# A change to a kernel

A Trainium2 kernel in raw Bass. Each change is traced through the code before it is run; then its result is given, and at the end why.

## The inputs

From the reference program:

~~~python
kernel_name = 'mk_flamingo_gated_d2_seqx_r8_96cc16'
~~~

The reference program's inputs, by name, type and shape:

~~~text
x: float32 [32, 64, 128]
ctx_1024: float32 [32, 64, 128]
mask_BxS2_bk0: bool [32, 64]
g_xattn: float32 [2]
g_ffn: float32 [2]
L0_xattn_ln_x_w: float32 [128]
L0_xattn_ln_x_b: float32 [128]
L0_xattn_ln_l_w: float32 [128]
L0_xattn_ln_l_b: float32 [128]
L0_xattn_Wq: float32 [128, 512]
L0_xattn_Wkv: float32 [128, 1024]
L0_xattn_q_scale: float32 [64]
L0_xattn_k_scale: float32 [64]
L0_xattn_Wo: float32 [512, 128]
L0_xattn_ln_o_w: float32 [128]
L0_xattn_ln_o_b: float32 [128]
L0_ffn_gate_w: float32 [16, 128]
L0_ffn_Wg: float32 [16, 256, 128]
L0_ffn_Wu: float32 [16, 256, 128]
L0_ffn_Wd: float32 [16, 128, 256]
L0_ffn_Ws_g: float32 [256, 128]
L0_ffn_Ws_u: float32 [256, 128]
L0_ffn_Ws_d: float32 [128, 256]
L1_xattn_wq_w: float32 [128, 128]
L1_xattn_wq_b: float32 [128]
L1_xattn_wk_w: float32 [128, 128]
L1_xattn_wk_b: float32 [128]
L1_xattn_wv_w: float32 [128, 128]
L1_xattn_wv_b: float32 [128]
L1_xattn_wo_w: float32 [128, 128]
L1_xattn_wo_b: float32 [128]
L1_ffn_w1: float32 [512, 128]
L1_ffn_b1: float32 [512]
L1_ffn_w2: float32 [128, 512]
L1_ffn_b2: float32 [128]
L1_ffn_gamma: float32 [128]
L1_ffn_beta: float32 [128]
~~~

## The kernel

This version passes the check below. Parts that the changes do not touch are left out, as marked.

~~~python
from contextlib import ExitStack
import concourse.bass as bass
from concourse import mybir
ALU = mybir.AluOpType
ACT = mybir.ActivationFunctionType
AX = mybir.AxisListType
F32 = mybir.dt.float32
BF16 = mybir.dt.bfloat16
U8 = mybir.dt.uint8
U32 = mybir.dt.uint32
P = 128
def wait(eng, sem, count):
    if isinstance(count, int) and count <= 0:
        return
    eng.wait_ge(sem, count)
class Steps:
    def __init__(self, eng, sem, base=0):
        self.eng, self.sem, self.base, self.n = eng, sem, base, 0
# ... lines 19 to 22 left out
def turns(eng, tiles, turn, first, last):
# ... lines 24 to 32 left out
def exists(t, tiles):
    return not isinstance(t, int) or 0 <= t < tiles
def next_norm(nc, v, ph, name):
    xs, moments, eps_row, neghalf = (v[n] for n in "xs moments eps_row neghalf".split())
    stats, mv, spare = (
        ph.enter_context(nc.sbuf_tensor(f"{name}_n{n}", [P, 2, k], F32)) for n, k in (("st", 6), ("mv", 2), ("sp", 1)))
    stats_ready, mv_ready, var_ready = (
        ph.enter_context(nc.semaphore(f"{name}_{n}")) for n in ("stats_ready", "mv_ready", "var_ready"))
# ... lines 41 to 55 left out
def build(nc, x, ctx, mask, g_xattn, g_ffn, ln_x_w, ln_x_b, ln_l_w, ln_l_b, Wq, Wkv, q_scale, k_scale, Wo,
          ln_o_w, ln_o_b, gate_w, Wg, Wu, Wd, Ws_g, Ws_u, Ws_d, wq_w, wq_b, wk_w, wk_b, wv_w, wv_b,
          wo_w, wo_b, w1, b1, w2, b2, gamma, beta, out):
    B, S, D = x.shape
    NT = B * S // P
    E = Wg.shape[0]
    CAP = S * 2 // E
    FE = Wg.shape[1]
    INNER = Wq.shape[1]
    DH0 = q_scale.shape[0]
    H0 = INNER // DH0
    HP = H0 // 2
# ... lines 68 to 74 stand in the diff
    with ExitStack() as whole:
        def sb(name, shape, dt=F32, at=whole):
            return at.enter_context(nc.sbuf_tensor(name, shape, dt))
        def sem(name, at=whole):
            return at.enter_context(nc.semaphore(name))
# ... lines 80 to 84 left out
        ident = sb("ident", [P, P])
# ... lines 86 to 89 left out
        cols = sb("cols", [P, 12])
        rows = sb("rows", [P, 6, D])
# ... lines 92 to 101 stand in the diff
        w1_t = sb("w1_t", [P, FF], BF16)
        w2_t = sb("w2_t", [P, FF // P, P], BF16)
        wmean = sb("wmean", [P, 2])
        wa_in = sem("wa_in")
        late_in = sem("late_in")
        LATE = 16 * 18
        FIRST_TILES = 2
        nat = sb("nat", [P, 6, P])
        nat_c = sb("nat_c", [P, 4, P])
        nat_g = sb("nat_g", [E, P])
# ... lines 112 to 118 stand in the diff
                sem(n, ph) for n in ("s_const", "s_dve", "s_gate", "s_stats", "s_pool"))
            tokrow = sb("tokrow", [P, P], at=ph)
            tmp = sb("tmp", [P, P], at=ph)
            tmp2 = sb("tmp2", [P, 2, NT, 4], at=ph)
# ... lines 123 to 128 stand in the diff
                    n = NT // 4
# ... lines 130 to 139 stand in the diff
                    n = NT // 4
# ... lines 141 to 153 stand in the diff
            def _(pool):
                pc = Steps(pool, s_pool)
                pc(nc.gpsimd.memset(ident[:], 0.0))
                pc(nc.gpsimd.affine_select(out=ident[:], in_=ident[:], compare_op=ALU.not_equal, fill=1.0,
# ... lines 158 to 164 stand in the diff
                    for a in range(2):
                        pool.dma_start(cols[a * DH0:(a + 1) * DH0, i:i + 1],
                                       v.rearrange("(d o) -> d o", o=1)).then_inc(cols_in, 16)
                pool.wait_ge(s_stats, 1)
                nc.gpsimd.tensor_tensor(moments[:, :, 0:FIRST_TILES, 1], moments[:, :, 0:FIRST_TILES, 1],
                                        neghalf[:, 0:2 * FIRST_TILES].rearrange("p (a t) -> p a t", a=2), ALU.pow)
            @block.vector
            def _(dve):
                d = Steps(dve, s_dve)
# ... lines 174 to 180 stand in the diff
                nc.vector.tensor_tensor(tmp[:], ident[:], tokrow[:], ALU.mult)
                d(nc.vector.tensor_reduce(tmp3[:], ident[:].rearrange("p (h e) -> p h e", e=8), AX.X, ALU.add))
                nc.vector.tensor_reduce(tokid[:], tmp[:], AX.X, ALU.add)
                d(nc.vector.tensor_reduce(quad[:], tmp3[:].rearrange("p (g h) -> p h g", h=4), AX.X, ALU.add))
# ... lines 185 to 195 left out
                nc.vector.tensor_scalar(moments[:, :, :, 0], m_sum, 0.5, None, ALU.mult)
                d(nc.vector.scalar_tensor_tensor(m_dif, m_dif, 0.25, m_dif, ALU.mult, ALU.mult))
# ... lines 198 to 203 stand in the diff
                dve.wait_ge(rows_in, 32)
                nc.vector.tensor_scalar(rows[:, 0:2, :], rows[:, 0:2, :], gates[:, 0:1], None, ALU.mult)
        attention_0(nc, locals())
        with ExitStack() as moe:
# ... lines 208 to 212 left out
            w_in = (sem("w_in0", moe), sem("w_in1", moe))
            routing(nc, locals())
            experts(nc, locals())
            combine(nc, locals())
        attention_1(nc, locals())
# ... lines 218 to 230 stand in the diff
        def pb(name):
            return ph.enter_context(nc.psum_tensor("a0_" + name, [P, 512], F32))
        def sem(name):
            return ph.enter_context(nc.semaphore("a0_" + name))
        xn = sb("xn", [P, 2, 2, D])
        kvT = sb("kvT", [P, 2, 4 * S])
        sq = sb("sq", [P, 2, INNER])
        ssq = sb("ssq", [P, 2, 3, H0])
# ... lines 239 to 272 stand in the diff
                sp.dma_start(nat[:, 2 * i:2 * i + 2, :], w.rearrange("(c p) d -> p c d", p=P)).then_inc(late_in, 16)
            sp.dma_start(nat[:, 4:6, :], Ws_d.rearrange("d (c f) -> d c f", f=P)).then_inc(late_in, 16)
# ... lines 275 to 279 left out
            for i, v in enumerate((wq_b, wk_b, wv_b)):
                sp.dma_start(cols[:, 5 + i:6 + i], v.rearrange("(d o) -> d o", o=1)).then_inc(late_in, 16)
            for i, v in enumerate((wo_b, b2, gamma, beta)):
                sp.dma_start(rows[:, 2 + i, :], v.rearrange("(o d) -> o d", o=1).to_broadcast([P, D])).then_inc(late_in, 16)
            sp.dma_start(b1row[:], b1.rearrange("(o d) -> o d", o=1).to_broadcast([P, FF])).then_inc(late_in, 16)
        FIRST, LAST = -1, NT + 1
        @block.gpsimd
        def _(pool):
            nc.gpsimd.tensor_tensor(moments[:, :, FIRST_TILES:NT, 1], moments[:, :, FIRST_TILES:NT, 1],
                                    neghalf[:, 0:2 * (NT - FIRST_TILES)].rearrange("p (a t) -> p a t", a=2),
                                    ALU.pow).then_inc(norms_ready, 1)
            def inverse_norm(t, tp, i):
# ... lines 292 to 297 stand in the diff
                nc.gpsimd.tensor_tensor(yr[:, tp, :], ymv[:, tp, 1:2], neghalf[:, 0:1], ALU.pow).then_inc(y_rstd, 1)
# ... lines 299 to 304 stand in the diff
                if exists(s, NT):
                    inverse_norm(s, sp, 2)
                if exists(s - 2, NT):
                    inverse_root(pool, s - 2)
# ... lines 309 to 418 stand in the diff
            def affine(t, tp):
                act.wait_ge(xT_done, t + 1)
# ... lines 421 to 483 stand in the diff
                    values(s, sp, 0)
                if back:
# ... lines 486 to 496 stand in the diff
            def normalise(t, tp):
                wait(dve, xT_done, t - 1)
                nc.vector.tensor_scalar(xn[:, tp, 0, :], cs[:, t, :], moments[:, 0, t, 0:1], moments[:, 0, t, 1:2],
# ... lines 500 to 505 stand in the diff
                nc.vector.tensor_reduce(ssq[:, tp, i, :], sq[:, (3 * tp + i) % 2, :].rearrange("p (h d) -> p h d", h=H0),
                                        AX.X, ALU.add).then_inc(reduced, 1)
# ... lines 508 to 547 stand in the diff
                dve.wait_ge(y_rstd, t + 1)
                dve.wait_ge(xb_ready, t + 1)
                nc.vector.scalar_tensor_tensor(xs[:, t, :], yw[:, tp, :], yr[:, tp, :], xb[:, tp, :],
                                               ALU.mult, ALU.add).then_inc(x_new, 1)
# ... lines 552 to 593 stand in the diff
    x_tok, sel_w, xnT_all = (v[n] for n in "x_tok sel_w xnT_all".split())
    NT, D, S, E, CAP, EPS = (v[n] for n in "NT D S E CAP EPS".split())
    nat, nat_c, nat_g, nat_1, nat_2, ws_t, w_c, w1_t, w2_t = (
        v[n] for n in "nat nat_c nat_g nat_1 nat_2 ws_t w_c w1_t w2_t".split())
    wmean, gates, rows, late_in, LATE, FF, MAGIC = (v[n] for n in "wmean gates rows late_in LATE FF MAGIC".split())
    QT = 4
    HT = P // E
    with ExitStack() as ph, nc.Block() as block:
        def sb(name, shape, dt=F32):
            return ph.enter_context(nc.sbuf_tensor("r_" + name, shape, dt))
        def pb(name):
            return ph.enter_context(nc.psum_tensor("r_" + name, [P, 512], F32))
        def sem(name):
            return ph.enter_context(nc.semaphore("r_" + name))
        xn = sb("xn", [P, NT, D])
        ex = sb("ex", [P, NT, E])
        mx = sb("mx", [P, NT])
# ... lines 611 to 632 left out
            sem(n) for n in ("xn_ready", "xT_done", "xT_ready", "logits_done",
                             "shifted", "exp_done", "soft", "sc_ready", "scT_done", "scT_ready", "choice",
                             "spread_ready", "index_done", "sel_ready", "sel_w_ready", "gathered", "taken", "w_turned",
                             "w_out", "wsum_ready", "wmean_done", "tern_ready", "tern_turned", "tern_out", "tern_chain"))
# ... lines 637 to 807 left out
def experts(nc, v):
    ident, x_tok, eo_T, w_nat, w_in = (v[n] for n in "ident x_tok eo_T w_nat w_in".split())
    NT, E, CAP, B = (v[n] for n in "NT E CAP B".split())
    N = B * CAP
    with ExitStack() as ph, nc.Block() as block:
        def sb(name, shape, dt=F32):
            return ph.enter_context(nc.sbuf_tensor("e_" + name, shape, dt))
        def pb(name):
            return ph.enter_context(nc.psum_tensor("e_" + name, [P, 512], F32))
        def sem(name):
            return ph.enter_context(nc.semaphore("e_" + name))
# ... lines 819 to 823 left out
        turned, wT_gu, wT_d, gate_done, up_done, act_done, h_ready, down_done, out_ready = (
            sem(n) for n in ("turned", "wT_gu", "wT_d", "gate_done", "up_done", "act_done", "h_ready", "down_done",
                             "out_ready"))
        FIRST, LAST = -1, E
# ... lines 828 to 836 left out
        def _(pe):
            def turn_over(e, ep):
# ... lines 839 to 886 left out
            def turn(s, sp):
                if exists(s, E):
                    gelu(s, sp)
                if exists(s + 1, E):
                    front(s + 1, 1 - sp)
            turns(act, E, turn, FIRST, LAST)
        @block.vector
        def _(dve):
# ... lines 895 to 903 left out
            def back(e, ep):
# ... lines 905 to 915 left out
def combine(nc, v):
    xs, ident, gates, ws_t = (v[n] for n in "xs ident gates ws_t".split())
    eo_T, sel_w, xnT_all = (v[n] for n in "eo_T sel_w xnT_all".split())
    NT, D, S, E, CAP = (v[n] for n in "NT D S E CAP".split())
    with ExitStack() as ph, nc.Block() as block:
        def sb(name, shape, dt=F32):
            return ph.enter_context(nc.sbuf_tensor("c_" + name, shape, dt))
        def pb(name):
            return ph.enter_context(nc.psum_tensor("c_" + name, [P, 512], F32))
        def sem(name):
            return ph.enter_context(nc.semaphore("c_" + name))
        staged = sb("staged", [P, 2, 3, P])
        turned = sb("turned", [P, 2, 3, P])
# ... lines 929 to 933 left out
        stage_ready, weights_ready, turn_done, turn_ready, up_done, act_done, h_ready, y_done, x_new = (
# ... lines 935 to 941 left out
            def turn(s, sp):
                if exists(s + 1, NT):
                    stage(s + 1, 1 - sp)
                if exists(s - 2, NT):
                    inverse_root(pool, s - 2)
# ... lines 947 to 972 left out
            def turn(s, sp):
                if exists(s, NT):
                    front(s, sp)
                if exists(s - 1, NT):
                    back(s - 1, 1 - sp)
# ... lines 978 to 990 left out
            def turn(s, sp):
                if exists(s + 1, NT):
                    stage_weights(s + 1, 1 - sp)
                if exists(s, NT):
                    front(s, sp)
# ... lines 996 to 1020 left out
    xs, cs, moments, neghalf, ident, quad = (
        v[n] for n in "xs cs moments neghalf ident quad".split())
    cols, rows, w_c = (v[n] for n in "cols rows w_c".split())
    NT, D, S, EPS = (v[n] for n in "NT D S EPS".split())
    G, DH = 4, 8
    HP = 2 * G
    with ExitStack() as ph, nc.Block() as block:
        def sb(name, shape, dt=F32):
            return ph.enter_context(nc.sbuf_tensor("a1_" + name, shape, dt))
        def pb(name, shape=(P, 512)):
            return ph.enter_context(nc.psum_tensor("a1_" + name, list(shape), F32))
        def sem(name):
            return ph.enter_context(nc.semaphore("a1_" + name))
        xn = sb("xn", [P, 2, 2, D])
# ... lines 1035 to 1039 left out
        mx = sb("mx", [P, 2, G, 4])
        pr = sb("pr", [P, 2, 4 * G, S])
        prT = sb("prT", [P, 2, HP // 2, P])
        rs = sb("rs", [P, 2, 4 * G])
        att = sb("att", [P, 2, D])
        oT = sb("oT", [P, 2, 2 * S])
        xb = sb("xb", [P, 2, D])
        p_s = pb("s", (P, G, 512))
        p_T, p_qv, p_pT, p_o = (pb(n) for n in "T qv pT o".split())
# ... lines 1049 to 1052 left out
            sem(n) for n in ("zeroed", "c_ready", "xn_ready", "turned",
                             "turned_out", "qkv_done", "q_ready", "k4_ready", "v_ready", "scored", "maxed",
                             "shifted", "exped", "pT_done", "prT_ready", "mixed", "inverse", "att_ready", "aT_done",
                             "oT_ready", "y_done", "xb_ready", "x_new"))
        row_stats, row_moments, keep_moments, inverse_root = next_norm(nc, v, ph, "a1")
        FIRST, LAST = -2, NT + 1
# ... lines 1059 to 1121 left out
            def att_T(t, tp):
                pe.wait_ge(att_ready, t + 1)
                nc.tensor.transpose(p_o[:, 320:320 + P], att[:, tp, :], ident[:]).then_inc(aT_done, 1)
            def out_proj(t, tp):
                pe.wait_ge(oT_ready, t + 1)
                nc.tensor.matmul(p_o[:, 0:D], oT[:, tp, :], w_c[:, 3, :], start=True, stop=True).then_inc(y_done, 1)
# ... lines 1128 to 1170 left out
            def exp(t, tp):
                act.wait_ge(shifted, t + 1)
                flat = pr[:, tp].rearrange("p h s -> p (h s)")
                nc.scalar.activation(flat, flat, ACT.Exp).then_inc(exped, 1)
            def probs_out(t, b):
                act.wait_ge(pT_done, 2 * t + b + 1)
                wait(act, mixed, 2 * (t - 1) + b + 1)
                nc.scalar.copy(prT[:, b].rearrange("p i k -> p (i k)"), p_pT[:]).then_inc(prT_ready, 1)
            def att_out(t, tp):
                act.wait_ge(aT_done, t + 1)
                wait(act, y_done, t)
                nc.scalar.activation(oT[:, tp, :], p_o[:, 320:320 + P], ACT.Identity, bias=cols[:, 7:8]).then_inc(oT_ready, 1)
# ... lines 1183 to 1223 left out
            def shift(t, tp):
                dve.wait_ge(maxed, t + 1)
                wait(dve, pT_done, 2 * (t - 1))
                nc.vector.tensor_tensor(pr[:, tp].rearrange("p (g h) s -> p g h s", g=G), s4,
                                        mx[:, tp].unsqueeze(3).to_broadcast([P, G, 4, S]),
                                        ALU.subtract).then_inc(shifted, 1)
# ... lines 1230 to 1269 left out
    gates, rows, b1row, w1_t, w2_t, wmean = (v[n] for n in "gates rows b1row w1_t w2_t wmean".split())
    NT, D, FF, EPS, MAGIC = (v[n] for n in "NT D FF EPS MAGIC".split())
# ... lines 1272 to 1274 left out
        def sb(name, shape, dt=F32):
            return ph.enter_context(nc.sbuf_tensor("f_" + name, shape, dt))
        def pb(name, dt=F32, n=512):
            return ph.enter_context(nc.psum_tensor("f_" + name, [P, n], dt))
        def sem(name):
            return ph.enter_context(nc.semaphore("f_" + name))
# ... lines 1281 to 1300 left out
        FIRST, LAST = -1, NP + 1
# ... lines 1302 to 1309 left out
            def turn(s, sp):
                if exists(s, NP):
                    wait(pool, x_new, s - 1)
                    for i in range(2):
                        last = nc.gpsimd.tensor_tensor(xb[:, sp, i, :], xs[:, 2 * s + i, :], rows[:, 3, :], ALU.add)
                    last.then_inc(xb_ready, 1)
# ... lines 1316 to 1318 left out
            def turn_over(t, tp):
                pe.wait_ge(hq_ready, t + 1)
                wait(pe, aT_ready, t)
                for i in range(2):
                    last = nc.tensor.transpose(p_a[:, i * P:(i + 1) * P], hq[:, tp, i, :], identb[:])
                last.then_inc(aT_done, 1)
# ... lines 1325 to 1504 left out
~~~

## The check

Each version is built for the chip and then run in the instruction-level simulator with its race detector on. The run must end, and the outputs must be finite and agree with the reference within bounds. A version can fail by a data race, a semaphore race, a deadlock, NaN or inf, wrong values, a read of memory that it has not written, or a refusal by the build. The simulator fills memory that was never written with NaN and refuses most reads of bytes that still belong to an earlier tile.

## Change 1, to the kernel above

~~~diff
--- before.py
+++ after.py
@@ -68,7 +68,6 @@
     FF = w1.shape[0]
     EPS = 1e-5
     MAGIC = 1.5 * 2.0 ** 23
-    NEG = -1e30
     x_tiles = x.rearrange("b s d -> (b s) d").rearrange("(t p) d -> p t d", p=P)
     c_tiles = ctx.rearrange("b s d -> (b s) d").rearrange("(t p) d -> p t d", p=P)
     o_tiles = out.rearrange("b s d -> (b s) d").rearrange("(t p) d -> p t d", p=P)
@@ -92,10 +91,9 @@
         b1row = sb("b1row", [P, FF])
         wq_a = sb("wq_a", [P, INNER])
         wkv_a = sb("wkv_a", [P, 2 * INNER])
-        wo_a = sb("wo_a", [P, HP // 2, 2, D])
-        maskrow = sb("maskrow", [1, B, S], U8)
-        maskbias = sb("maskbias", [1, NT, 4, S], BF16)
-        ones = sb("ones", [1, P], BF16)
+        wo_a = sb("wo_a", [P, HP, D])
+        masked = sb("masked", [P, B, S], U8)
+        maskcol = sb("maskcol", [P, B])
         gw_t = sb("gw_t", [P, E])
         ws_t = sb("ws_t", [P, 6, P])
         w_c = sb("w_c", [P, 4, P])
@@ -112,7 +110,8 @@
         nat_1 = sb("nat_1", [P, FF // P, P])
         nat_2 = sb("nat_2", [P, FF])
         with ExitStack() as ph, nc.Block() as block:
-            rows_in, cols_in, gates_in, mask_in = (sem(n, ph) for n in ("rows_in", "cols_in", "gates_in", "mask_in"))
+            rows_in, cols_in, gates_in, mask_in, maskcol_in = (
+                sem(n, ph) for n in ("rows_in", "cols_in", "gates_in", "mask_in", "maskcol_in"))
             x_in = [sem(f"x_in{c}", ph) for c in range(4)]
             c_in = [sem(f"c_in{c}", ph) for c in range(4)]
             s_const, s_dve, s_gate, s_stats, s_pool = (
@@ -123,6 +122,8 @@
             stats = sb("stats", [P, 2, NT, 6], at=ph)
             tmp3 = sb("tmp3", [P, P // 8], at=ph)
             gin = sb("gin", [P, 4], at=ph)
+            maskrep = sb("maskrep", [P, B, S], U8, at=ph)
+            maskraw = sb("maskraw", [P, B // 2], U8, at=ph)
             @block.sync
             def _(sp):
                 for c in range(4):
@@ -130,10 +131,7 @@
                     sp.dma_start(xs[:, c * n:(c + 1) * n, :], x_tiles[:, c * n:(c + 1) * n, :]).then_inc(x_in[c], 16)
                 sp.dma_start(wq_a[:], Wq).then_inc(wa_in, 16)
                 sp.dma_start(wkv_a[:], Wkv).then_inc(wa_in, 16)
-                for a in range(2):
-                    for j in range(HP // 2):
-                        src = Wo.rearrange("(j a h d) n -> j a d h n", j=HP // 2, a=2, h=2)[j, a]
-                        sp.dma_start(wo_a[a * DH0:(a + 1) * DH0, j], src).then_inc(wa_in, 16)
+                sp.dma_start(wo_a[:], Wo.rearrange("(j p) n -> p j n", p=P)).then_inc(wa_in, 16)
             @block.scalar
             def _(act):
                 for c in range(4):
@@ -141,13 +139,11 @@
                     act.dma_start(cs[:, c * n:(c + 1) * n, :], c_tiles[:, c * n:(c + 1) * n, :]).then_inc(c_in[c], 16)
                 for i, v in enumerate((g_xattn, g_ffn)):
                     act.dma_start(gin[:, 2 * i:2 * i + 2], v.rearrange("(o d) -> o d", o=1).to_broadcast([P, 2])).then_inc(gates_in, 16)
+                for b in range(2):
+                    act.dma_start(maskraw[b * S:(b + 1) * S, :], mask.rearrange("(t b) s -> b s t", b=2)[b],
+                                  allow_slow_non_contiguous=True).then_inc(maskcol_in, 16)
                 for i, v in enumerate((ln_o_w, ln_o_b)):
                     act.dma_start(rows[:, i, :], v.rearrange("(o d) -> o d", o=1).to_broadcast([P, D])).then_inc(rows_in, 16)
-                act.wait_ge(mask_in, 16)
-                nc.scalar.activation(maskbias[:, :, 0:4:3, :], maskrow[:].rearrange("o (t b) s -> o t b s", b=2),
-                                     ACT.Copy, scale=-NEG, bias=NEG)
-                nc.scalar.activation(maskbias[:, :, 1:3, :], maskrow[:].rearrange("o (t b) s -> o t b s", b=2),
-                                     ACT.Copy, scale=0.0)
                 act.wait_ge(gates_in, 32)
                 nc.scalar.activation(gates[:], gin[:], ACT.Tanh).then_inc(s_gate, 1)
             @block.gpsimd
@@ -158,7 +154,7 @@
                                            base=0, pattern=[[-1, P]], channel_multiplier=1))
                 nc.gpsimd.iota(tokrow[:], pattern=[[0, 2], [1, S]], base=0, channel_multiplier=0,
                                allow_small_or_imprecise_dtypes=True).then_inc(s_const, 1)
-                pool.dma_start(maskrow[:], mask.rearrange("(o b) s -> o b s", o=1)).then_inc(mask_in, 16)
+                pool.dma_start(maskrep[:], mask.rearrange("(o b) s -> o b s", o=1).to_broadcast([P, B, S])).then_inc(mask_in, 16)
                 for i, v in enumerate((ln_x_w, ln_x_b, ln_l_w, ln_l_b)):
                     pool.dma_start(cols[:, i:i + 1], v.rearrange("(d o) -> d o", o=1)).then_inc(cols_in, 16)
                 for i, v in ((8, q_scale), (9, k_scale)):
@@ -174,7 +170,7 @@
                 nc.vector.memset(neghalf[:], -0.5)
                 nc.vector.memset(eps_row[:, 0:1], 0.0)
                 nc.vector.memset(eps_row[:, 1:2], EPS)
-                nc.vector.memset(ones[:], 1.0)
+                d(nc.vector.memset(maskcol[:], 1.0))
                 dve.wait_ge(s_pool, 2)
                 dve.wait_ge(s_const, 1)
                 nc.vector.tensor_copy(identb[:], ident[:])
@@ -198,6 +194,11 @@
                 d(nc.vector.scalar_tensor_tensor(var, var, 1.0 / D, m_dif, ALU.mult, ALU.add))
                 nc.vector.tensor_scalar(moments[:, 0, :, 1], var[:, 0], EPS, None, ALU.add)
                 nc.vector.tensor_scalar(moments[:, 1, :, 1], var[:, 1], 1.0 + EPS, EPS * EPS, ALU.mult, ALU.add).then_inc(s_stats, 1)
+                dve.wait_ge(mask_in, 16)
+                dve.wait_ge(maskcol_in, 32)
+                nc.vector.tensor_scalar(masked[:], maskrep[:], 0, None, ALU.is_equal)
+                for b in range(2):
+                    nc.vector.tensor_copy(maskcol[b * S:(b + 1) * S, b:B:2], maskraw[b * S:(b + 1) * S, :])
                 dve.wait_ge(cols_in, 16 * 8)
                 nc.vector.scalar_tensor_tensor(cols[:, 4:5], cols[:, 8:9], 8.0, cols[:, 9:10], ALU.mult, ALU.mult)
                 dve.wait_ge(s_gate, 1)
@@ -218,13 +219,14 @@
         ffn_1(nc, locals(), o_tiles)
 def attention_0(nc, v):
     xs, cs, moments, neghalf, ident = (v[n] for n in "xs cs moments neghalf ident".split())
-    cols, rows, wq_a, wkv_a, wo_a, maskbias, ones = (
-        v[n] for n in "cols rows wq_a wkv_a wo_a maskbias ones".split())
+    cols, rows, wq_a, wkv_a, wo_a, masked, maskcol = (
+        v[n] for n in "cols rows wq_a wkv_a wo_a masked maskcol".split())
     NT, D, S, INNER, H0, HP, DH0, EPS, FF = (v[n] for n in "NT D S INNER H0 HP DH0 EPS FF".split())
     FIRST_TILES, late_in, nat, nat_c, nat_g, nat_1, nat_2, b1row = (
         v[n] for n in "FIRST_TILES late_in nat nat_c nat_g nat_1 nat_2 b1row".split())
     Ws_g, Ws_u, Ws_d, gate_w, wq_w, wk_w, wv_w, wo_w, w1, w2, wq_b, wk_b, wv_b, wo_b, b1, b2, gamma, beta = (
         v[n] for n in "Ws_g Ws_u Ws_d gate_w wq_w wk_w wv_w wo_w w1 w2 wq_b wk_b wv_b wo_b b1 b2 gamma beta".split())
+    W = DH0 + 1
     with ExitStack() as ph, nc.Block() as block:
         def sb(name, shape, dt=F32):
             return ph.enter_context(nc.sbuf_tensor("a0_" + name, shape, dt))
@@ -239,34 +241,36 @@
         rn = sb("rn", [P, 2, 3, H0])
         qn = sb("qn", [P, 2, INNER])
         kn = sb("kn", [P, 2, INNER])
-        qbd = sb("qbd", [P, 2, 2, HP, 2, S])
+        qT = sb("qT", [P, 2, HP, P])
         kT = sb("kT", [P, 2, 2, HP, P])
-        vaug = sb("vaug", [P, 2, 2, H0, DH0 + 1])
+        vaug = sb("vaug", [P, 2, 2, H0, W])
         mx = sb("mx", [P, 2, HP])
         pr = sb("pr", [P, 2, HP, P])
         prT = sb("prT", [P, 2, HP, P])
         rsum = sb("rsum", [P, 2, HP])
-        att = sb("att", [P, 2, HP, DH0])
-        attT = sb("attT", [P, 2, HP // 2, 2, 2, S])
+        att = sb("att", [P, HP, 2, DH0])
+        attT = sb("attT", [P, HP, P])
         xb = sb("xb", [P, 2, D])
         yst = sb("yst", [P, 2, 6])
         ymv = sb("ymv", [P, 2, 2])
         yr = sb("yr", [P, 2, 1])
         yw = sb("yw", [P, 2, D])
         spare = sb("spare", [P, 1])
-        p_q, p_k0, p_k1, p_v, p_tr, p_s, p_pT, p_o = (pb(n) for n in "q k0 k1 v tr s pT o".split())
-        qk_bank = (p_q, p_k0, p_k1)
-        vproj_done, norms_ready = (sem(n) for n in ("vproj_done", "norms_ready"))
+        p_c, p_k0, p_k1, p_tr, p_s0, p_s1, p_o0, p_o1 = (pb(n) for n in "c k0 k1 tr s0 s1 o0 o1".split())
+        proj_bank = (p_c, p_k0, p_k1)
+        p_s, p_o = (p_s0, p_s1), (p_o0, p_o1)
+        y_at = slice(HP * W, HP * W + D)
         row_stats, row_moments, keep_moments, inverse_root = next_norm(nc, v, ph, "a0")
-        zeroed, xn_ready, xT_done, kvT_ready, proj_done, squared, reduced, normed, scaled, v_ready = (
-            sem(n) for n in ("zeroed", "xn_ready", "xT_done", "kvT_ready", "proj_done", "squared", "reduced",
-                             "normed", "scaled", "v_ready"))
-        turned, turned_out, scored, shifted, exped, pT_done, prT_ready, mixed, att_ready, attT_done, attT_ready = (
-            sem(n) for n in ("turned", "turned_out", "scored", "shifted", "exped", "pT_done", "prT_ready", "mixed",
-                             "att_ready", "attT_done", "attT_ready"))
-        y_done, y_stats, y_rstd, y_read, xb_ready, y_chain, x_new, maxed, inverted = (
-            sem(n) for n in ("y_done", "y_stats", "y_rstd", "y_read", "xb_ready", "y_chain", "x_new",
-                             "maxed", "inverted"))
+        norms_ready, xn_ready, xT_done, affined, kv_masked, proj_done, squared, reduced, normed, scaled = (
+            sem(n) for n in ("norms_ready", "xn_ready", "xT_done", "affined", "kv_masked", "proj_done", "squared",
+                             "reduced", "normed", "scaled"))
+        vproj_done, v_ready, weigh_ready, q_turned, k_turned, qT_ready, kT_ready, scored, maxed, shifted, exped = (
+            sem(n) for n in ("vproj_done", "v_ready", "weigh_ready", "q_turned", "k_turned", "qT_ready", "kT_ready",
+                             "scored", "maxed", "shifted", "exped"))
+        pT_done, prT_ready, mixed, inverted, att_ready, attT_done, attT_ready = (
+            sem(n) for n in ("pT_done", "prT_ready", "mixed", "inverted", "att_ready", "attT_done", "attT_ready"))
+        y_done, y_stats, y_rstd, y_read, xb_ready, y_chain, x_new = (
+            sem(n) for n in ("y_done", "y_stats", "y_rstd", "y_read", "xb_ready", "y_chain", "x_new"))
         @block.sync
         def _(sp):
             for i, w in enumerate((Ws_g, Ws_u)):
@@ -292,6 +296,10 @@
                 pool.wait_ge(reduced, 3 * t + i + 1)
                 nc.gpsimd.tensor_tensor(rn[:, tp, i, :], ssq[:, tp, i, :], neghalf[:, 0:H0], ALU.pow)\
                     .then_inc(normed, 1)
+            def weigh(t, tp):
+                wait(pool, mixed, 2 * (t - 1))
+                nc.gpsimd.tensor_copy(vaug[:, tp, :, :, DH0], maskcol[:, bass.ds(2 * t, 2)].unsqueeze(2)
+                                      .to_broadcast([P, 2, H0])).then_inc(weigh_ready, 1)
             def out_norm(t, tp):
                 nc.gpsimd.tensor_tensor(xb[:, tp, :], xs[:, t, :], rows[:, 1, :], ALU.add).then_inc(xb_ready, 1)
                 pool.wait_ge(y_stats, t + 1)
@@ -299,6 +307,7 @@
             def turn(s, sp):
                 if exists(s, NT):
                     inverse_norm(s, sp, 0)
+                    weigh(s, sp)
                     inverse_norm(s, sp, 1)
                 if exists(s - 2, NT):
                     out_norm(s - 2, sp)
@@ -309,110 +318,128 @@
             turns(pool, NT, turn, FIRST, LAST)
         @block.tensor
         def _(pe):
-            pe.wait_ge(v["wa_in"], 16 * 6)
+            pe.wait_ge(v["wa_in"], 16 * 3)
             def xT(t, tp):
                 pe.wait_ge(xn_ready, t + 1)
-                wait(pe, turned_out, 4 * (t - 1))
-                nc.tensor.transpose(p_tr[:, 0:P], xn[:, tp, 0, :], ident[:])
-                nc.tensor.transpose(p_tr[:, P:2 * P], xn[:, tp, 1, :], ident[:]).then_inc(xT_done, 1)
+                wait(pe, scaled, 3 * t - 2)
+                nc.tensor.transpose(p_c[:, 0:P], xn[:, tp, 0, :], ident[:])
+                nc.tensor.transpose(p_c[:, P:2 * P], xn[:, tp, 1, :], ident[:]).then_inc(xT_done, 1)
             def project(t, tp, i):
                 if i == 0:
-                    pe.wait_ge(kvT_ready, 2 * t + 2)
-                wait(pe, scaled, 3 * (t - 1) + i + 1)
+                    pe.wait_ge(affined, 2 * t + 2)
+                elif i == 1:
+                    pe.wait_ge(kv_masked, t + 1)
+                    wait(pe, v_ready, 2 * t)
+                else:
+                    wait(pe, scaled, 3 * t)
                 cols_ = slice(S, 3 * S) if i == 0 else slice((i - 1) * 2 * S, i * 2 * S)
-                nc.tensor.matmul(qk_bank[i][:], kvT[:, tp, cols_], wq_a[:] if i == 0 else wkv_a[:, 0:INNER],
+                nc.tensor.matmul(proj_bank[i][:], kvT[:, tp, cols_], wq_a[:] if i == 0 else wkv_a[:, 0:INNER],
                                  start=True, stop=True).then_inc(proj_done, 1)
             def project_v(t, tp, b):
-                wait(pe, v_ready, 2 * t + b)
-                nc.tensor.matmul(p_v[:], kvT[:, tp, b * 2 * S:(b + 1) * 2 * S], wkv_a[:, INNER:2 * INNER],
+                if b == 0:
+                    pe.wait_ge(scaled, 3 * t + 2)
+                else:
+                    pe.wait_ge(v_ready, 2 * t + 1)
+                nc.tensor.matmul(p_k0[:], kvT[:, tp, b * 2 * S:(b + 1) * 2 * S], wkv_a[:, INNER:2 * INNER],
                                  start=True, stop=True).then_inc(vproj_done, 1)
-            def turn_over(t, tp, i):
-                pe.wait_ge(scaled, 3 * t + i + 1)
-                if i == 0:
-                    pe.wait_ge(kvT_ready, 2 * t + (4 if exists(t + 1, NT) else 2))
+            def turn_queries(t, tp):
+                pe.wait_ge(scaled, 3 * t + 1)
+                wait(pe, prT_ready, 2 * t)
+                for h in range(HP):
+                    last = nc.tensor.transpose(p_tr[:, h * P:(h + 1) * P], qn[:, tp, h * P:(h + 1) * P], ident[:])
+                last.then_inc(q_turned, 1)
+            def turn_keys(t, b):
+                pe.wait_ge(scaled, 3 * t + b + 2)
+                if b == 0:
+                    pe.wait_ge(qT_ready, t + 1)
                 else:
-                    pe.wait_ge(turned_out, 4 * t + i + 1)
-                src = qn[:, tp, :] if i == 0 else kn[:, i - 1, :]
+                    pe.wait_ge(kT_ready, 2 * t + 1)
                 for h in range(HP):
-                    last = nc.tensor.transpose(p_tr[:, h * P:(h + 1) * P], src[:, h * P:(h + 1) * P], ident[:])
-                last.then_inc(turned, 1)
-            def scores(t, tp, b):
-                pe.wait_ge(turned_out, 4 * t + 3 + b)
-                wait(pe, shifted, 2 * t + b)
-                nc.tensor.matmul(p_s[:], ones[:],
-                                 maskbias[:, t, 2 * b:2 * b + 2, :].rearrange("o c s -> o (c s)").unsqueeze(1)
-                                 .to_broadcast([1, HP, P]), start=True, stop=False, skip_group_check=True)
+                    last = nc.tensor.transpose(p_tr[:, h * P:(h + 1) * P], kn[:, b, h * P:(h + 1) * P], ident[:])
+                last.then_inc(k_turned, 1)
+            def before_scores(t):
+                pe.wait_ge(qT_ready, t + 1)
+                pe.wait_ge(kT_ready, 2 * t + 2)
+                wait(pe, shifted, 2 * t)
+            def scores(t, tp):
                 for h in range(HP):
-                    last = nc.tensor.matmul(p_s[:, h * P:(h + 1) * P], qbd[:, tp, b, h, :, :], kT[:, tp, b, h, :],
-                                            start=False, stop=True, skip_group_check=True)
+                    for a, b in ((0, 0), (1, 1), (0, 1), (1, 0)):
+                        half = slice(a * DH0, (a + 1) * DH0)
+                        last = nc.tensor.matmul(p_s[a][b * S:(b + 1) * S, h * P:(h + 1) * P],
+                                                qT[half, tp, h, b * S:(b + 1) * S], kT[half, tp, b, h, :],
+                                                start=True, stop=True)
                 last.then_inc(scored, 1)
-            def probs_T(t, tp, b):
-                pe.wait_ge(exped, 2 * t + b + 1)
-                wait(pe, prT_ready, 2 * t + b)
+            def probs_T(t, a):
+                pe.wait_ge(exped, 2 * t + a + 1)
+                if a == 0:
+                    wait(pe, attT_ready, t)
+                else:
+                    pe.wait_ge(prT_ready, 2 * t + 1)
                 for h in range(HP):
-                    last = nc.tensor.transpose(p_pT[:, h * P:(h + 1) * P], pr[:, b, h, :], ident[:])
+                    last = nc.tensor.transpose(p_tr[:, h * P:(h + 1) * P], pr[:, a, h, :], ident[:])
                 last.then_inc(pT_done, 1)
-            def mix(t, tp, b):
-                pe.wait_ge(prT_ready, 2 * t + b + 1)
-                pe.wait_ge(v_ready, 2 * t + b + 1)
-                if b == 0:
-                    wait(pe, y_read, t)
-                else:
-                    pe.wait_ge(attT_ready, 2 * t + 1)
+            def mix(t, tp, a):
+                pe.wait_ge(prT_ready, 2 * t + a + 1)
+                if a == 0:
+                    pe.wait_ge(v_ready, 2 * t + 2)
+                    pe.wait_ge(weigh_ready, t + 1)
+                wait(pe, att_ready, 2 * t - 1 + a)
                 for h in range(HP):
-                    for a in range(2):
-                        last = nc.tensor.matmul(p_o[a * S:(a + 1) * S, h * (DH0 + 1):(h + 1) * (DH0 + 1)],
-                                                prT[:, b, h, a * S:(a + 1) * S], vaug[:, tp, b, 2 * h + a, :],
+                    for b in range(2):
+                        last = nc.tensor.matmul(p_o[a][b * S:(b + 1) * S, h * W:(h + 1) * W],
+                                                prT[:, a, h, b * S:(b + 1) * S], vaug[:, tp, b, 2 * h + a, :],
                                                 start=True, stop=True)
                 last.then_inc(mixed, 1)
-            def att_T(t, tp, b):
-                pe.wait_ge(att_ready, 2 * t + b + 1)
-                for j in range(HP // 2):
-                    last = nc.tensor.transpose(p_o[:, j * P:(j + 1) * P],
-                                               att[:, b, 2 * j:2 * j + 2, :], ident[:])
+            def att_T(t):
+                pe.wait_ge(att_ready, 2 * t + 2)
+                if exists(t + 1, NT):
+                    pe.wait_ge(kT_ready, 2 * t + 4)
+                else:
+                    pe.wait_ge(prT_ready, 2 * t + 2)
+                for h in range(HP):
+                    last = nc.tensor.transpose(p_tr[:, h * P:(h + 1) * P], att[:, h].rearrange("p a d -> p (a d)"), ident[:])
                 last.then_inc(attT_done, 1)
-            def out_proj(t, tp):
-                pe.wait_ge(attT_ready, 2 * t + 2)
-                for n in range(HP):
-                    j, a = n // 2, n % 2
-                    last = nc.tensor.matmul(p_o[:, 0:D], attT[:, tp, j, a, :, :], wo_a[:, j, a, :],
-                                            start=(n == 0), stop=(n == HP - 1))
+            def out_proj(t):
+                pe.wait_ge(attT_ready, t + 1)
+                wait(pe, y_read, t)
+                for h in range(HP):
+                    last = nc.tensor.matmul(p_o1[:, y_at], attT[:, h, :], wo_a[:, h, :],
+                                            start=(h == 0), stop=(h == HP - 1))
                 last.then_inc(y_done, 1)
             def turn(s, sp):
                 now, back, tail = exists(s, NT), exists(s - 1, NT), exists(s - 2, NT)
                 if now:
                     project(s, sp, 0)
                 if back:
-                    turn_over(s - 1, 1 - sp, 2)
-                    scores(s - 1, 1 - sp, 0)
+                    turn_keys(s - 1, 1)
+                if now:
+                    project(s, sp, 1)
+                if back:
+                    before_scores(s - 1)
                 if tail:
-                    att_T(s - 2, sp, 1)
-                if now:
-                    project(s, sp, 1)
+                    att_T(s - 2)
+                if back:
+                    scores(s - 1, 1 - sp)
+                if now:
+                    project(s, sp, 2)
                 if exists(s + 1, NT):
                     xT(s + 1, 1 - sp)
                 if tail:
-                    out_proj(s - 2, sp)
-                if back:
-                    scores(s - 1, 1 - sp, 1)
-                if now:
-                    project(s, sp, 2)
-                if back:
-                    probs_T(s - 1, 1 - sp, 0)
+                    out_proj(s - 2)
+                if back:
+                    probs_T(s - 1, 0)
                 if now:
                     project_v(s, sp, 0)
                 if back:
+                    probs_T(s - 1, 1)
                     mix(s - 1, 1 - sp, 0)
-                    probs_T(s - 1, 1 - sp, 1)
-                if now:
-                    turn_over(s, sp, 0)
+                if now:
+                    turn_queries(s, sp)
+                if back:
+                    mix(s - 1, 1 - sp, 1)
+                if now:
                     project_v(s, sp, 1)
-                if back:
-                    att_T(s - 1, 1 - sp, 0)
-                if now:
-                    turn_over(s, sp, 1)
-                if back:
-                    mix(s - 1, 1 - sp, 1)
+                    turn_keys(s, 0)
             turns(pe, NT, turn, FIRST, LAST)
         @block.scalar
         def _(act):
@@ -421,63 +448,55 @@
                 wait(act, vproj_done, 2 * (t - 1))
                 groups = kvT[:, tp, :].rearrange("p (g s) -> p g s", g=4)
                 for c, dst in ((0, groups[:, 0:4:3, :]), (1, groups[:, 1:3, :])):
-                    nc.scalar.activation(dst, p_tr[:, c * P:(c + 1) * P].rearrange("p (b s) -> p b s", b=2),
+                    nc.scalar.activation(dst, p_c[:, c * P:(c + 1) * P].rearrange("p (b s) -> p b s", b=2),
                                          ACT.Identity, bias=cols[:, 2 * c + 1:2 * c + 2],
-                                         scale=cols[:, 2 * c:2 * c + 1]).then_inc(kvT_ready, 1)
+                                         scale=cols[:, 2 * c:2 * c + 1]).then_inc(affined, 1)
             def square(t, tp, i):
                 act.wait_ge(proj_done, 3 * t + i + 1)
                 wait(act, reduced, 3 * t + i - 1)
-                nc.scalar.activation(sq[:, (3 * tp + i) % 2, :], qk_bank[i][:], ACT.Square).then_inc(squared, 1)
+                nc.scalar.activation(sq[:, (3 * tp + i) % 2, :], proj_bank[i][:], ACT.Square).then_inc(squared, 1)
             def values(t, tp, b):
-                if isinstance(t, int) and t == 0:
-                    act.wait_ge(zeroed, 1)
                 act.wait_ge(vproj_done, 2 * t + b + 1)
-                wait(act, mixed, 2 * (t - 2) + b + 1)
-                nc.scalar.copy(vaug[:, tp, b, :, 0:DH0],
-                               p_v[:].rearrange("p (h d) -> p h d", h=H0)).then_inc(v_ready, 1)
+                wait(act, mixed, 2 * (t - 1))
+                nc.scalar.activation(vaug[:, tp, b, :, 0:DH0], p_k0[:].rearrange("p (h d) -> p h d", h=H0), ACT.Copy,
+                                     scale=maskcol[:, bass.ds(2 * t + b, 1)]).then_inc(v_ready, 1)
             def queries_out(t, tp):
-                if isinstance(t, int) and t == 0:
-                    act.wait_ge(zeroed, 2)
-                act.wait_ge(turned, 3 * t + 1)
-                wait(act, scored, 2 * (t - 1))
-                for a in range(2):
-                    nc.scalar.activation(qbd[a * S:(a + 1) * S, tp, :, :, a, :],
-                                         p_tr[a * S:(a + 1) * S, :].rearrange("p (h b s) -> p b h s", h=HP, b=2),
-                                         ACT.Copy).then_inc(turned_out, 1)
+                act.wait_ge(q_turned, t + 1)
+                wait(act, scored, t - 1)
+                nc.scalar.copy(qT[:, tp].rearrange("p h k -> p (h k)"), p_tr[:]).then_inc(qT_ready, 1)
             def keys_out(t, tp, b):
-                act.wait_ge(turned, 3 * t + 2 + b)
-                wait(act, scored, 2 * (t - 2) + b + 1)
+                act.wait_ge(k_turned, 2 * t + b + 1)
+                wait(act, scored, t - 1)
                 nc.scalar.activation(kT[:, tp, b, :, :], p_tr[:].rearrange("p (h k) -> p h k", h=HP), ACT.Copy,
-                                     scale=cols[:, 4:5]).then_inc(turned_out, 1)
-            def exp(t, b):
-                act.wait_ge(shifted, 2 * t + b + 1)
-                nc.scalar.activation(pr[:, b], pr[:, b], ACT.Exp).then_inc(exped, 1)
-            def probs_out(t, b):
-                act.wait_ge(pT_done, 2 * t + b + 1)
-                wait(act, mixed, 2 * (t - 1) + b + 1)
-                nc.scalar.copy(prT[:, b].rearrange("p h k -> p (h k)"), p_pT[:]).then_inc(prT_ready, 1)
-            def att_out(t, tp, b):
-                act.wait_ge(attT_done, 2 * t + b + 1)
+                                     scale=cols[:, 4:5]).then_inc(kT_ready, 1)
+            def exp(t, a):
+                act.wait_ge(shifted, 2 * t + a + 1)
+                nc.scalar.activation(pr[:, a], pr[:, a], ACT.Exp).then_inc(exped, 1)
+            def probs_out(t, a):
+                act.wait_ge(pT_done, 2 * t + a + 1)
+                wait(act, mixed, 2 * (t - 1) + a + 1)
+                nc.scalar.copy(prT[:, a].rearrange("p h k -> p (h k)"), p_tr[:]).then_inc(prT_ready, 1)
+            def att_out(t):
+                act.wait_ge(attT_done, t + 1)
                 wait(act, y_done, t)
-                nc.scalar.copy(attT[:, tp, :, :, b, :],
-                               p_o[:, 0:HP // 2 * P].rearrange("p (j a s) -> p j a s", j=HP // 2, a=2)).then_inc(attT_ready, 1)
-            def turn(s, sp):
-                now, back = exists(s, NT), exists(s - 1, NT)
+                nc.scalar.copy(attT[:].rearrange("p h k -> p (h k)"), p_tr[:]).then_inc(attT_ready, 1)
+            def turn(s, sp):
+                now, back, tail = exists(s, NT), exists(s - 1, NT), exists(s - 2, NT)
                 if now:
                     square(s, sp, 0)
                 if back:
                     keys_out(s - 1, 1 - sp, 1)
-                if exists(s - 2, NT):
-                    att_out(s - 2, sp, 1)
                 if now:
                     square(s, sp, 1)
+                if tail:
+                    att_out(s - 2)
+                if now:
+                    square(s, sp, 2)
+                if back:
+                    exp(s - 1, 0)
                 if exists(s + 1, NT):
                     affine(s + 1, 1 - sp)
                 if back:
-                    exp(s - 1, 0)
-                if now:
-                    square(s, sp, 2)
-                if back:
                     probs_out(s - 1, 0)
                     exp(s - 1, 1)
                 if now:
@@ -486,11 +505,8 @@
                     probs_out(s - 1, 1)
                 if now:
                     queries_out(s, sp)
-                if back:
-                    att_out(s - 1, 1 - sp, 0)
-                if now:
+                    values(s, sp, 1)
                     keys_out(s, sp, 0)
-                    values(s, sp, 1)
             turns(act, NT, turn, FIRST, LAST)
         @block.vector
         def _(dve):
@@ -500,6 +516,11 @@
                                         ALU.subtract, ALU.mult)
                 nc.vector.tensor_scalar(xn[:, tp, 1, :], xs[:, t, :], moments[:, 1, t, 0:1], moments[:, 1, t, 1:2],
                                         ALU.subtract, ALU.mult).then_inc(xn_ready, 1)
+            def replace_masked(t, tp):
+                dve.wait_ge(affined, 2 * t + 2)
+                groups = kvT[:, tp, :].rearrange("p (g s) -> p g s", g=4)
+                nc.vector.copy_predicated(groups[:, 0:4:3, :], masked[:, 2 * t:2 * t + 2, :],
+                                          groups[:, 1:3, 0:1].to_broadcast([P, 2, S])).then_inc(kv_masked, 1)
             def reduce(t, tp, i):
                 dve.wait_ge(squared, 3 * t + i + 1)
                 wait(dve, normed, 3 * (t - 2) + i + 1)
@@ -508,40 +529,40 @@
             def scale(t, tp, i):
                 dve.wait_ge(normed, 3 * t + i + 1)
                 if i == 0:
-                    wait(dve, turned, 3 * (t - 2) + 1)
+                    wait(dve, q_turned, t - 1)
                     dst = qn[:, tp, :]
                 else:
-                    wait(dve, turned, 3 * (t - 1) + i + 1)
+                    wait(dve, k_turned, 2 * (t - 1) + i)
                     dst = kn[:, i - 1, :]
                 nc.vector.scalar_tensor_tensor(dst.rearrange("p (h d) -> p h d", h=H0),
                                                rn[:, tp, i, :].unsqueeze(2).to_broadcast([P, H0, DH0]), 1e12,
-                                               qk_bank[i][:].rearrange("p (h d) -> p h d", h=H0),
+                                               proj_bank[i][:].rearrange("p (h d) -> p h d", h=H0),
                                                ALU.min, ALU.mult).then_inc(scaled, 1)
-            s3 = p_s[:].rearrange("p (h k) -> p h k", h=HP)
-            def shift(t, b):
-                dve.wait_ge(scored, 2 * t + b + 1)
-                nc.vector.tensor_reduce(mx[:, b, :], s3, AX.X, ALU.max).then_inc(maxed, 1)
-                dve.wait_ge(maxed, 2 * t + b + 1)
-                wait(dve, pT_done, 2 * (t - 1) + b + 1)
-                nc.vector.tensor_tensor(pr[:, b], s3, mx[:, b, :].unsqueeze(2).to_broadcast([P, HP, P]),
+            def shift(t, a):
+                dve.wait_ge(scored, t + 1)
+                s3 = p_s[a][:].rearrange("p (h k) -> p h k", h=HP)
+                nc.vector.tensor_reduce(mx[:, a, :], s3, AX.X, ALU.max).then_inc(maxed, 1)
+                dve.wait_ge(maxed, 2 * t + a + 1)
+                wait(dve, pT_done, 2 * (t - 1) + a + 1)
+                nc.vector.tensor_tensor(pr[:, a], s3, mx[:, a, :].unsqueeze(2).to_broadcast([P, HP, P]),
                                         ALU.subtract).then_inc(shifted, 1)
-            def attend(t, b):
-                dve.wait_ge(mixed, 2 * t + b + 1)
-                o3 = p_o[:, 0:HP * (DH0 + 1)].rearrange("p (h d) -> p h d", h=HP)
-                nc.vector.reciprocal(rsum[:, b, :], o3[:, :, DH0]).then_inc(inverted, 1)
-                dve.wait_ge(inverted, 2 * t + b + 1)
-                wait(dve, attT_done, 2 * (t - 1) + b + 1)
-                nc.vector.tensor_tensor(att[:, b], o3[:, :, 0:DH0],
-                                        rsum[:, b, :].unsqueeze(2).to_broadcast([P, HP, DH0]),
+            def attend(t, a):
+                dve.wait_ge(mixed, 2 * t + a + 1)
+                o3 = p_o[a][:, 0:HP * W].rearrange("p (h d) -> p h d", h=HP)
+                nc.vector.reciprocal(rsum[:, a, :], o3[:, :, DH0]).then_inc(inverted, 1)
+                dve.wait_ge(inverted, 2 * t + a + 1)
+                wait(dve, attT_done, t)
+                nc.vector.tensor_tensor(att[:, :, a, :], o3[:, :, 0:DH0],
+                                        rsum[:, a, :].unsqueeze(2).to_broadcast([P, HP, DH0]),
                                         ALU.mult).then_inc(att_ready, 1)
             def read_output(t, tp):
                 dve.wait_ge(y_done, t + 1)
                 y = Steps(dve, y_chain, 2 * t)
-                y(nc.vector.bn_stats(yst[:, tp, :], p_o[:, 0:D]))
+                y(nc.vector.bn_stats(yst[:, tp, :], p_o1[:, y_at]))
                 nc.vector.memset(spare[:], 0.0)
                 y(nc.vector.bn_aggr(ymv[:, tp, :], yst[:, tp, :]))
                 nc.vector.tensor_scalar(ymv[:, tp, 1:2], ymv[:, tp, 1:2], EPS, None, ALU.add).then_inc(y_stats, 1)
-                nc.vector.scalar_tensor_tensor(yw[:, tp, :], p_o[:, 0:D], ymv[:, tp, 0:1], rows[:, 0, :],
+                nc.vector.scalar_tensor_tensor(yw[:, tp, :], p_o1[:, y_at], ymv[:, tp, 0:1], rows[:, 0, :],
                                                ALU.subtract, ALU.mult).then_inc(y_read, 1)
             def write_output(t, tp):
                 dve.wait_ge(y_read, t + 1)
@@ -552,42 +573,38 @@
             def turn(s, sp):
                 now, back, tail = exists(s, NT), exists(s - 1, NT), exists(s - 2, NT)
                 if tail:
+                    attend(s - 2, 0)
                     attend(s - 2, 1)
                 if exists(s + 1, NT):
-                    if isinstance(s, int) and s + 1 == FIRST_TILES:
+                    if s + 1 == FIRST_TILES:
                         dve.wait_ge(norms_ready, 1)
                     normalise(s + 1, 1 - sp)
-                if isinstance(s, int) and s == 0:
-                    nc.vector.memset(vaug[:], 1.0).then_inc(zeroed, 1)
-                    nc.vector.memset(qbd[:], 0.0).then_inc(zeroed, 1)
                 if now:
                     reduce(s, sp, 0)
+                    reduce(s, sp, 1)
                 if back:
                     shift(s - 1, 0)
                 if now:
-                    reduce(s, sp, 1)
+                    scale(s, sp, 0)
+                if back:
+                    shift(s - 1, 1)
+                if now:
+                    scale(s, sp, 1)
+                    reduce(s, sp, 2)
                 if tail:
                     read_output(s - 2, sp)
-                if back:
-                    shift(s - 1, 1)
-                if now:
-                    scale(s, sp, 0)
+                if exists(s + 1, NT):
+                    replace_masked(s + 1, 1 - sp)
                 if tail:
                     write_output(s - 2, sp)
-                if now:
-                    scale(s, sp, 1)
-                if tail:
                     row_stats(dve, s - 2, sp, x_new)
                 if now:
-                    reduce(s, sp, 2)
-                if back:
-                    attend(s - 1, 0)
+                    scale(s, sp, 2)
                 if tail:
                     row_moments(dve, s - 2, sp)
                     keep_moments(dve, s - 2, sp)
-                if now:
-                    scale(s, sp, 2)
-            turns(dve, NT, turn, FIRST, LAST)
+            for s in range(FIRST, LAST + 1):
+                turn(s, s % 2)
 def routing(nc, v):
     xs, moments, neghalf, ident, tokid, gw_t = (
         v[n] for n in "xs moments neghalf ident tokid gw_t".split())
~~~

### Trace

1. The diff, in order.
   - Setup: `NEG`, `maskrow`, `maskbias` and `ones` go. `masked` [P,B,S] U8 and `maskcol` [P,B] arrive, and `wo_a` becomes [P,HP,D].
   - Loads: `maskrep` and `maskraw`, with `mask_in` and `maskcol_in`. `wo_a` now takes one DMA.
   - Vector setup: a memset of `maskcol`, the `is_equal`, and two copies.
   - attention_0 buffers: `qT` replaces `qbd`; `att` and `attT` are single-buffered. The banks are c, k0, k1, tr, s0, s1, o0, o1. `y_at` lies in o1.
   - Pool: `weigh`. PE: most waits and the turn order. ACT: copies, the `maskcol` scale, turn order. DVE: `replace_masked`, `shift`, `attend`, turn order, plain Python loop.

2. Shapes. The iota pattern of 2 by S over P columns gives S=64. `y_at = slice(HP * W, HP * W + D)` and the transposes fit DH0=64, HP=4, H0=8, INNER=512, W=65, D=128. `y_at` is 260:388, inside 512. Eight banks of [P,512] F32 fill PSUM exactly. SBUF shrinks by more in `qbd` and `attT` than the small mask buffers add.

3. Is the masking arithmetic right? Groups 0 and 3 hold context; groups 1 and 2 hold latents. `copy_predicated` puts the first latent column over masked context columns. A duplicate key leaves the row maximum unchanged, and `maskcol` of 0 removes its value and its weight in column DH0. For b=0 context is partitions 0:64, for b=1 64:128, matching `maskcol[b * S:(b + 1) * S, b:B:2]`. The other halves keep 1.0. The result equals masking.

4. Who writes `maskcol` first? `d(nc.vector.memset(maskcol[:], 1.0))` passes through the step chain before the two copies, which also wait for `maskcol_in` 32, two DMAs of 16. `masked` follows `mask_in` 16. Readers sit in the next Block. `Steps` has its body left out; its use elsewhere is as an increment with a wait.

5. Head order. `qT` partitions are (a d) of heads 2h+a. `att[:, :, a, :]` flattened per h gives (a d), and `wo_a` row h*128+a*64+d matches. `wa_in` 16*3 counts three DMAs.

6. Scores tiles. Row tiles a=0 and a=1 run with K=64. The Trainium skill (PSUM page) says different row tiles must not hit one bank at once. Outputs go to `p_s[a]`, so row tiles use separate banks. Each matmul is its own start/stop group, so cleared bits do no harm.

7. Does `p_tr` lose data? Its order in a turn is keys 1, `att_T`, `probs_T` 0, `probs_T` 1, queries, keys 0. These wait for `kT_ready` 2t+1 or `qT_ready`, `kT_ready` 2t+4, `attT_ready` t, `prT_ready` 2t+1, `prT_ready` 2t. At s=1 `probs_T(0,0)` has no `attT_ready` wait, but `before_scores(0)` already waited `kT_ready` 2. Every reuse follows the ACT copy.

8. `p_c` and `p_k0`. `xT(t)` waits `scaled` 3t-2, which is `scale(t-1,0)`; `square` precedes it through `reduced`. `project(t,0)` waits `affined` 2t+2. `project_v(t,0)` waits `scaled` 3t+2, and `project(t,1)` waits `v_ready` 2t. `project(t,2)` waits `scaled` 3t. Closed.

9. Deadlock, by hand. Turn -1: normalise 0, xT 0, affine 0, replace 0. Turn 0: PE projects 0, 1, 2 (`kv_masked` 1 is there), xT(1) needs `scaled` 1, and DVE reaches it after `reduced` 2. `square(0,2)` needs `reduced` 1, then `affine(1)`, then `replace_masked(1)`. Turn 1: DVE `reduce(1,1)` needs project(1,1), issued before `before_scores(0)`. `shift(0,0)`, `scale(1,0)`, `shift(0,1)`, `scale(1,1)` (needs `k_turned` 1) feed `project_v(1,0)` at `scaled` 5. Turn 2: `att_T(0)` needs `att_ready` 2, DVE's first work, and `kT_ready` 4 after `square(2,0)`. `out_proj(0)` needs `attT_ready` 1, after `square(2,1)`. Tail turn NT+1 uses `prT_ready` instead. No cycle appears.

10. Buffer reuse. `weigh(t)` and `values(t)` wait `mixed` 2(t-1), which covers tile t-2. `qT` and `kT` wait `scored` t-1. `scale(t,1)` and `scale(t,2)` wait `k_turned` 2t-1 and 2t. `attend` waits `attT_done` t before overwriting the single `att`, and `att_out` waits `y_done` t. These hold.

11. Bank o1. Its accesses are `mix(t,·,1)` by PE in columns 0:260, `attend(t,1)` by DVE, `out_proj(t)` by PE in 260:388, and `read_output(t)` by DVE, which reads `p_o1[:, y_at]` twice. `attend` is guarded on both sides by `att_ready`. The removed `mix` had `wait(pe, y_read, t)`. Now `y_read` is waited only in `out_proj`. In turn s, PE issues `out_proj(s-2)` and later `mix(s-1,1)`; DVE runs `read_output(s-2)` in the same turn. Does anything place that read before `mix(s-1,1)`?

12. At s=2, `mix(1,·,1)` waits `prT_ready` 4 and `att_ready` 2. `att_ready` 2 comes from `attend(0,1)`, at the start of DVE's turn. `prT_ready` 4 goes back through `pT_done` and `exped` to `shift(1,1)`, which DVE issues before `read_output(0)`. The earlier PE waits reach `scaled` 7 and 8, that is `scale(2,0)` and `scale(2,1)`, also before `read_output(0)`. `weigh_ready` 2 and `v_ready` 4 date from turn 1, and `xn_ready` 4 from the turn's start. ACT's `values(2,0)` and `probs_out(1,1)` wait on nothing after it. `y_read` 1 is first demanded by `out_proj(1)` in turn 3. Nothing orders the two.

13. The bytes are disjoint: 0:260 against 260:388. The Trainium skill (PSUM page) nevertheless counts a TensorE write and a VectorE read of one bank and quadrant together as a collision even at disjoint columns. Both cover all quadrants. The mix usually comes after two exponentials and two copies, so the read may finish first; order by time is no guard.

14. Forecast. Arithmetic, slots and deadlock close. The one open place is PE's `mix(s-1,1)` against DVE's `read_output(s-2)` in bank o1, possible in each turn from s=2 to NT. It should be reported as an unordered bank conflict if order is judged per bank. If only bytes are judged, or only actual overlap in time, the version would pass.

Verdict before the run: it fails with a data race (chance of passing: 45 in 100).

### Result

The version failed with a data race.

~~~text
PsumBankConflict: PSUM bank conflict (core 0): PE WRITE(a0_o1) and the earlier DVE READ(a0_o1) both use PSUM bank 7, partitions 0-31, and nothing orders them: the earlier instruction is DVE instruction #100 and engine PE is only synchronized with DVE instructions through #94.
Prior Instruction I-1422 : DVE TensorScalarPtr out=[dt.float32@a0_yw_set:[[256, 128], [1, 128]]] in=[dt.float32@a0_o1_set+260:[[512, 128], [1, 128]], dt.float32@a0_ymv_set:[[4, 128], [1, 1]], dt.float32@rows_set:[[768, 128], [1, 128]]] op0=AluOpType.subtract reverse0=False op1=AluOpType.mult reverse1=False apply_transpose=False is_tensor_scalar_addr=False is_scalar_tensor_tensor=True is_tensor_tensor_scan=False negate_second_output=False  update:S[a0_y_read]++1
Current Instruction I-553 :  PE Matmult wait:S[a0_att_ready]>=2 out=[dt.float32@a0_o1_set:[[512, 64], [1, 65]]] in=[dt.float32@a0_vaug_set+1105:[[2080, 128], [1, 65]], dt.float32@a0_prT_set+512:[[1024, 128], [1, 64]]] start_tensor_calc=True stop_tensor_calc=True tile_size=(128, 64) tile_position=(0, 0) 
~~~

## Trying a fix

Steps 11 to 13 found this fault: PE's `mix(1, ·, 1)`, waiting `att_ready` 2, writes bank 7 (`a0_o1`) unordered against DVE #100, the `yw` read of `read_output(0)`; PE knows DVE only through #94. A repair must make `mix(t, ·, 1)` wait for `y_read` t.

~~~diff
--- before.py
+++ after.py
@@ -385,4 +385,6 @@
                     pe.wait_ge(weigh_ready, t + 1)
                 wait(pe, att_ready, 2 * t - 1 + a)
+                if a == 1:
+                    wait(pe, y_read, t)
                 for h in range(HP):
                     for b in range(2):
~~~

`y_read` t follows both bank reads of `read_output(t - 1)`, so the next write of `a0_o1` is ordered. No cycle should arise: that read needs `out_proj(t - 1)` and the projections, all issued on PE before `mix(t, ·, 1)`, and `scaled` counts already reachable. For t = 0 the wait vanishes. No space is added. The remaining risk is a later fault that this stop hid, in the last turns or in the values. Chance of passing: 83 in 100.

The patched version passed the check.

The run confirms that `wait(pe, y_read, t)` orders `mix(t, ·, 1)` after the read, and that no further fault stops the check; the patched version was not run on a chip. The patch cures the fault. It gives up that mix's overlap with `read_output(t - 1)`, and PE's work queued behind the mix waits as well. "must make" is too strong: `read_output(s - 2)` placed between `scale(s, 0)` and `shift(s - 1, 1)` would also be ordered, through `prT_ready`; that was not run. It must stay after `scale(s, 0)`, because `xT(s + 1)` waits for that count and PE issues it before `out_proj(s - 2)`. `out_proj`'s own `y_read` wait is now redundant.

## Why change 1 failed

The rule that decides the case is the one in the Trainium skill's PSUM page: accesses of different engines are kept apart by bank and 32-partition quadrant, so disjoint columns do not help. Before the change, `mix` itself held `wait(pe, y_read, t)` for its first half, which ordered the whole tile's writes after the previous tile's output read.

On a chip an overlap would raise the collision error and could spoil the read. Only timing stood between them; whether they overlap there is not run.

The trace in hindsight. The forecast of the failure was right. Steps 11 to 13 decided it, and the race report bears them out.

Step 11 is false in "`attend` is guarded on both sides by `att_ready`": its front guard is `dve.wait_ge(mixed, 2 * t + a + 1)`; only the later PE writes wait `att_ready`. Step 11's "Now `y_read` is waited only in `out_proj`" and step 12's "first demanded by `out_proj(1)`" hold for PE alone: DVE's `write_output` also has `dve.wait_ge(y_read, t + 1)`, which does not order PE.

The counts in steps 7, 8 and 10 hold. Steps 4 and 9 lean on left-out bodies, of `Steps` and `turns`. The failing run settles step 14's doubt: order is judged per bank, without an overlap in time. The trace named no second fault, and the patched version showed none in the check.

To carry over. When a change packs a second result into free columns of a PSUM bank, list every engine's accesses to that bank and check that each cross-engine pair that shares a 32-partition quadrant is ordered, by a wait or a chain of waits, even where the columns are disjoint.
